# Start-up loads: first x group fetched tile by tile, with gates, clips and biases moved later on the sync queue

A Trainium2 kernel in raw Bass, reviewed for correctness before it was run.

## The reference

~~~python
import numpy as np
import jax
import jax.numpy as jnp
def _softmax(x, axis=-1):
    return jax.nn.softmax(x, axis=axis)
def _gelu(x):
    return jax.nn.gelu(x, approximate=True)
def _silu(x):
    return jax.nn.silu(x)
def _sigmoid(x):
    return jax.nn.sigmoid(x)
def _layernorm(x, axis=-1, eps=1e-05):
    m = jnp.mean(x, axis=axis, keepdims=True)
    v = jnp.var(x, axis=axis, keepdims=True)
    return (x - m) / jnp.sqrt(v + eps)
def _scatter_add(tgt, idx, src, axis=0):
    return tgt.at[idx].add(src)
def _segment_sum(src, seg, n):
    return jax.ops.segment_sum(src, seg, n)
kernel_name = 'mk_flamingo_gated_d1_seqx_r2_54b98f'
def setup_inputs(seed: int=0):
    np.random.seed(seed)
    _w = jnp.asarray
    def _rec_inputs():
        import jax
        import jax.numpy as jnp
        _rk = jax.random.key(seed)
        x = -0.0002928 + 1 * jax.random.normal(jax.random.fold_in(_rk, 1), (32, 256, 512), jnp.float32)
        _lenS = 256 - jax.random.randint(jax.random.fold_in(_rk, 7), (32,), 0, max(1, 256 // 4) + 1, jnp.int32)
        _lenS2 = 256 - jax.random.randint(jax.random.fold_in(_rk, 8), (32,), 0, max(1, 256 // 4) + 1, jnp.int32)
        _ctx_1024P = jax.random.normal(jax.random.fold_in(_rk, 11), (32, 16, 512), jnp.float32)
        _ctx_1024c = jax.random.dirichlet(jax.random.fold_in(_rk, 511), 0.3 * jnp.ones((16,), jnp.float32), (32, 256))
        _ctx_1024t = jnp.einsum('bsk,bkd->bsd', _ctx_1024c, _ctx_1024P)
        _ctx_1024t = _ctx_1024t * jax.lax.rsqrt(jnp.mean(jnp.square(_ctx_1024t)) + 1e-12) * 0.953939
        ctx_1024 = -1.39393e-06 + 0.999914 * (_ctx_1024t + 0.3 * jax.random.normal(jax.random.fold_in(_rk, 611), (32, 256, 512), jnp.float32))
        _g = jax.random.normal(jax.random.fold_in(_rk, 9001), (2, 1), jnp.float32)
        _g = jnp.sign(_g) * jnp.maximum(jnp.abs(_g), 1.0) + (_g == 0) * 1.0
        g_xattn = _g[0]
        g_ffn = _g[1]
        return (x, ctx_1024, g_xattn, g_ffn)
    x, ctx_1024, g_xattn, g_ffn = _rec_inputs()
    def _L0_xattn_setup():
        import jax, jax.numpy as jnp
        import numpy as np
        HEADS = 16
        def _mha(query, key, value, Wq, bq, Wk, bk, Wv, bv, Wo, bo):
            B, S, D = query.shape
            dk = D // HEADS
            def proj(x, W, b):
                y = jnp.einsum('bsd,ed->bse', x, W) + b
                return y.reshape(B, S, HEADS, dk).transpose(0, 2, 1, 3)
            q = proj(query, Wq, bq)
            k = proj(key, Wk, bk)
            v = proj(value, Wv, bv)
            scores = jnp.einsum('bhqd,bhkd->bhqk', q, k) / jnp.sqrt(jnp.asarray(dk, q.dtype))
            p = jax.nn.softmax(scores, axis=-1)
            x = jnp.einsum('bhqk,bhkd->bhqd', p, v)
            x = x.transpose(0, 2, 1, 3).reshape(B, S, D)
            return jnp.einsum('bsd,ed->bse', x, Wo) + bo
        key = jax.random.key(seed)
        ks = jax.random.split(key, 8)
        B, S, D = (2, 1024, 512)
        scale = 1.0 / np.sqrt(D)
        return {'query': jax.random.normal(ks[0], (B, S, D), jnp.float32), 'key': jax.random.normal(ks[1], (B, S, D), jnp.float32), 'value': jax.random.normal(ks[2], (B, S, D), jnp.float32), 'Wq': jax.random.normal(ks[3], (D, D), jnp.float32) * scale, 'bq': jnp.zeros((D,), jnp.float32), 'Wk': jax.random.normal(ks[4], (D, D), jnp.float32) * scale, 'bk': jnp.zeros((D,), jnp.float32), 'Wv': jax.random.normal(ks[5], (D, D), jnp.float32) * scale, 'bv': jnp.zeros((D,), jnp.float32), 'Wo': jax.random.normal(ks[6], (D, D), jnp.float32) * scale, 'bo': jnp.zeros((D,), jnp.float32)}
    _L0_xattn_all = _L0_xattn_setup()
    _L0_xattn_in = {k: v for k, v in _L0_xattn_all.items() if k in ('Wq', 'bq', 'Wk', 'bk', 'Wv', 'bv', 'Wo', 'bo')}
    del _L0_xattn_all
    def _L0_ffn_setup():
        import jax, jax.numpy as jnp
        import numpy as np
        QMAX = 127.0
        def _ste_round(v):
            return v + jax.lax.stop_gradient(jnp.round(v) - v)
        def _act_fake_quant(x, clip_factor):
            scale = jax.nn.sigmoid(clip_factor) * jnp.max(jnp.abs(x)) / QMAX
            return jnp.clip(_ste_round(x / scale), -QMAX - 1.0, QMAX) * scale
        def _weight_fake_quant(w):
            scale = jnp.max(jnp.abs(w), axis=1, keepdims=True) / QMAX
            return jnp.clip(_ste_round(w / scale), -QMAX - 1.0, QMAX) * scale
        key = jax.random.key(seed)
        k1, k2, k3, k4 = jax.random.split(key, 4)
        B, S, H, I = (8, 4096, 512, 1408)
        return {'x': jax.random.normal(k1, (B, S, H), dtype=jnp.float32), 'clip_x': jnp.full((1,), 4.0, dtype=jnp.float32), 'clip_down': jnp.full((1,), 4.0, dtype=jnp.float32), 'w_gate': jax.random.normal(k2, (I, H), dtype=jnp.float32) * 0.02, 'w_up': jax.random.normal(k3, (I, H), dtype=jnp.float32) * 0.02, 'w_down': jax.random.normal(k4, (H, I), dtype=jnp.float32) * 0.02}
    _L0_ffn_all = _L0_ffn_setup()
    _L0_ffn_in = {k: v for k, v in _L0_ffn_all.items() if k in ('clip_x', 'clip_down', 'w_gate', 'w_up', 'w_down')}
    del _L0_ffn_all
    return {'x': x, 'ctx_1024': ctx_1024, 'g_xattn': g_xattn, 'g_ffn': g_ffn, 'L0_xattn_Wq': _L0_xattn_in['Wq'], 'L0_xattn_bq': _L0_xattn_in['bq'], 'L0_xattn_Wk': _L0_xattn_in['Wk'], 'L0_xattn_bk': _L0_xattn_in['bk'], 'L0_xattn_Wv': _L0_xattn_in['Wv'], 'L0_xattn_bv': _L0_xattn_in['bv'], 'L0_xattn_Wo': _L0_xattn_in['Wo'], 'L0_xattn_bo': _L0_xattn_in['bo'], 'L0_ffn_clip_x': _L0_ffn_in['clip_x'], 'L0_ffn_clip_down': _L0_ffn_in['clip_down'], 'L0_ffn_w_gate': _L0_ffn_in['w_gate'], 'L0_ffn_w_up': _L0_ffn_in['w_up'], 'L0_ffn_w_down': _L0_ffn_in['w_down']}
def reference(x, ctx_1024, g_xattn, g_ffn, L0_xattn_Wq, L0_xattn_bq, L0_xattn_Wk, L0_xattn_bk, L0_xattn_Wv, L0_xattn_bv, L0_xattn_Wo, L0_xattn_bo, L0_ffn_clip_x, L0_ffn_clip_down, L0_ffn_w_gate, L0_ffn_w_up, L0_ffn_w_down):
    import jax
    import jax.numpy as jnp
    def _L0_xattn_ref(query, key, value, Wq, bq, Wk, bk, Wv, bv, Wo, bo):
        import jax, jax.numpy as jnp
        import numpy as np
        HEADS = 16
        def _mha(query, key, value, Wq, bq, Wk, bk, Wv, bv, Wo, bo):
            B, S, D = query.shape
            dk = D // HEADS
            def proj(x, W, b):
                y = jnp.einsum('bsd,ed->bse', x, W) + b
                return y.reshape(B, S, HEADS, dk).transpose(0, 2, 1, 3)
            q = proj(query, Wq, bq)
            k = proj(key, Wk, bk)
            v = proj(value, Wv, bv)
            scores = jnp.einsum('bhqd,bhkd->bhqk', q, k) / jnp.sqrt(jnp.asarray(dk, q.dtype))
            p = jax.nn.softmax(scores, axis=-1)
            x = jnp.einsum('bhqk,bhkd->bhqd', p, v)
            x = x.transpose(0, 2, 1, 3).reshape(B, S, D)
            return jnp.einsum('bsd,ed->bse', x, Wo) + bo
        return _mha(query, key, value, Wq, bq, Wk, bk, Wv, bv, Wo, bo)
    def _L0_ffn_ref(x, clip_x, clip_down, w_gate, w_up, w_down):
        import jax, jax.numpy as jnp
        import numpy as np
        QMAX = 127.0
        def _ste_round(v):
            return v + jax.lax.stop_gradient(jnp.round(v) - v)
        def _act_fake_quant(x, clip_factor):
            scale = jax.nn.sigmoid(clip_factor) * jnp.max(jnp.abs(x)) / QMAX
            return jnp.clip(_ste_round(x / scale), -QMAX - 1.0, QMAX) * scale
        def _weight_fake_quant(w):
            scale = jnp.max(jnp.abs(w), axis=1, keepdims=True) / QMAX
            return jnp.clip(_ste_round(w / scale), -QMAX - 1.0, QMAX) * scale
        xq = _act_fake_quant(x, clip_x[0])
        gate = jnp.einsum('bsh,ih->bsi', xq, _weight_fake_quant(w_gate))
        up = jnp.einsum('bsh,ih->bsi', xq, _weight_fake_quant(w_up))
        h = _act_fake_quant(jax.nn.silu(gate) * up, clip_down[0])
        return jnp.einsum('bsi,hi->bsh', h, _weight_fake_quant(w_down))
    x = x + jnp.tanh(g_xattn[0]) * _L0_xattn_ref(_layernorm(x, axis=-1), ctx_1024, ctx_1024, L0_xattn_Wq, L0_xattn_bq, L0_xattn_Wk, L0_xattn_bk, L0_xattn_Wv, L0_xattn_bv, L0_xattn_Wo, L0_xattn_bo)
    x = x + jnp.tanh(g_ffn[0]) * _L0_ffn_ref(_layernorm(x, axis=-1), L0_ffn_clip_x, L0_ffn_clip_down, L0_ffn_w_gate, L0_ffn_w_up, L0_ffn_w_down)
    return x
_drawn_inputs = setup_inputs
def setup_inputs(seed=0):
    import zlib
    import numpy as np
    out = dict(_drawn_inputs(seed))
    spreads = {'L0_xattn_bq': (0.0, 0.44),
     'L0_xattn_bk': (0.0, 0.8),
     'L0_xattn_bv': (0.0, 0.1),
     'L0_xattn_bo': (0.0, 0.1)}
    factors = {}
    for name, (base, spread) in spreads.items():
        noise = np.random.default_rng([zlib.crc32(name.encode()), seed]).standard_normal(out[name].shape)
        drawn = base * np.exp(spread * noise) if base else spread * noise
        out[name] = jnp.asarray(drawn.astype(out[name].dtype))
    for name, factor in factors.items():
        out[name] = (out[name] * factor).astype(out[name].dtype)
    return out
~~~

## The kernel before

This version passed the check below.

Parts that the change does not touch are left out, as marked.

~~~python
from contextlib import ExitStack
import concourse.bass as bass
from concourse import mybir
F32 = mybir.dt.float32
F16 = mybir.dt.float16
I32 = mybir.dt.int32
BF16 = mybir.dt.bfloat16
ALU = mybir.AluOpType
ACT = mybir.ActivationFunctionType
AX_X = mybir.AxisListType.X
RMAX = bass.bass_isa.ReduceOp.max
P = 128
WS = 16.0
QMAX = 127.0
MAGIC = 1.5 * 2.0 ** 23
EPS = 1e-5
NEWTON = 3
RSQRT_BITS = 1597463007.0
HIST = ("hi", "lo")
def gated_block_kernel(nc, x, ctx, g_xattn, g_ffn, Wq, bq, Wk, bk, Wv, bv, Wo, bo,
                       clip_x, clip_down, w_gate, w_up, w_down, out):
    B, S, D = x.shape
    I = w_gate.shape[0]
    H = 16
    DK = D // H
    G = 2 * S
    NG = B * S // G
    NT = G // P
    KC = D // P
    HPC = P // DK
    IC = I // P
    KH = S // P
    NU = H * 2 // 2
    NGR = NU // 2
    assert G == 512 and KC == 4 and NT == 4 and I % P == 0 and KH == 2
    SC = WS * WS
    STK = 6 * 16
    xg = x.rearrange("b s d -> (b s) d").rearrange("(g t p) d -> g p t d", t=NT, p=P)
    cg = ctx.rearrange("b s d -> (b s) d").rearrange("(g t p) d -> g p t d", t=NT, p=P)
    og = out.rearrange("b s d -> (b s) d").rearrange("(g t p) d -> g p t d", t=NT, p=P)
    h_dram = nc.dram_tensor("h_spill", [NG, P, IC * G], F32, kind="Internal").ap()
    qk_dram = nc.dram_tensor("qk_spill", [KC, P, 4, G], F16, kind="Internal").ap()
    wgu_dram = nc.dram_tensor("wgu_turned", [P, 2 * (w_gate.shape[0] // P), x.shape[2]], BF16, kind="Internal").ap()
    wd_dram = nc.dram_tensor("wd_turned", [P, w_gate.shape[0] // P, x.shape[2]], BF16, kind="Internal").ap()
    es = ExitStack()
    with es:
        sem_names = {}
        def sem(name):
            return es.enter_context(nc.semaphore(name))
        def alloc(stack, name, shape, dt):
            return stack.enter_context(nc.sbuf_tensor(name, shape, dt))
# ... lines 52 to 61 left out
        def col(k):
            return small[:, k:k + 1]
        (GX, GF, CX, CD, TGX, TGX256, TGF, M1, M1A, SIGX, SIGD, SX, INVX, M2, M2A, SH, INVH,
         CDN, EX, ED, EX1, ED1, S1, S2, TGX16, SPARE, SPARE2) = range(27)
        p1 = ExitStack()
        xbuf = alloc(p1, "xbuf", [P, NT, D], F32)
        cbuf = alloc(p1, "cbuf", [P, NT, D], F32)
        xh = alloc(p1, "xh", [P, NT, D], F16)
# ... lines 70 to 84 left out
        ndev = alloc(p1, "ndev", [P, NT, D], F32)
        tgbo = alloc(p1, "tgbo", [P, D], F32)
        bvr = alloc(p1, "bvr", [P, 2, KC, P], F16)
        bqk = alloc(p1, "bqk", [P, 3, KC], F32)
        bst = alloc(p1, "bst", [P, NT, 6], F32)
        mv = alloc(p1, "mv", [P, NT, 2], F32)
# ... lines 91 to 125 left out
        pbs = [es.enter_context(nc.psum_tensor(f"bank{n}", [P, 512], F32)) for n in range(4, 8)]
        spair = [es.enter_context(nc.psum_tensor(f"spair{n}", [P, 2, 512], F32)) for n in range(2)]
# ... lines 128 to 131 left out
        ident_ready = sem("ident_ready")
        small_in = sem("small_in")
        bias_in = sem("bias_in")
        tanh_done = sem("tanh_done")
        const_done = sem("const_done")
# ... lines 137 to 143 left out
        w_copied_s = sem("w_copied_s")
        x_in = sem("x_in")
        c_in = sem("c_in")
        x_stats = sem("x_stats")
# ... lines 148 to 242 left out
        hq_ready = sem("hq_ready")
        d_mm = sem("d_mm")
        y_scaled = sem("y_scaled")
        y_ready = sem("y_ready")
        y_out = [sem(f"y_out{n}") for n in range(3)]
        def wait(eng, sem, value, alone=False):
            if isinstance(value, int):
                if value > 0:
                    eng.wait_ge(sem, value)
                return
            eng.wait_ge(sem, value)
            if alone:
                eng.sem_inc(waits_passed, 1)
        block = es.enter_context(nc.Block())
        pr_flat = pr[:, :, :, :, :].rearrange("p a b c q -> p (a b c q)")
        pr_parts = pr_flat[:, NT * D:2 * NT * D].bitcast(F16)
        w_buf = (xres[:, :, :], ndev[:, :, :], v[:, :, :], pr_flat[:, 0:NT * D].rearrange("p (t d) -> p t d", t=NT))
        w_hb = (oh[:, :, :], pr_parts[:, 0:NT * D].rearrange("p (t d) -> p t d", t=NT))
        w_lb = (ol[:, :, :], pr_parts[:, NT * D:2 * NT * D].rearrange("p (t d) -> p t d", t=NT))
        w_nat = [w.rearrange("(t p) d -> p t d", p=P) for w in (Wq, Wk, Wv, Wo)]
        wgu_nat = [w.rearrange("(t p) d -> p t d", p=P) for w in (w_gate, w_up)]
        wd_nat = w_down.rearrange("(c p) i -> p c i", p=P)
        w_turned_b = wf[:, :].bitcast(BF16)
        NPAIR = IC
        NPIECE = NPAIR + KC
        def piece_cols(k):
            return (2 * k, 2 * k + 2) if k < NPAIR else (2 * IC + k - NPAIR, 2 * IC + k - NPAIR + 1)
        def piece_loads(k):
            return 32 * min(k + 1, NPAIR) + 16 * max(k + 1 - NPAIR, 0)
        def piece_turns(k):
            return 32 * min(k + 1, NPAIR) + 48 * max(k + 1 - NPAIR, 0)
        def piece_rounds(k):
            return 2 * min(k + 1, NPAIR) + max(k + 1 - NPAIR, 0)
        def piece_tile(buf, a):
            return buf[:, a * D:a * D + D]
        y_two = yh[:, 0:2 * NT * D].rearrange("p (a t d) -> p a t d", a=2, t=NT)
        work_two = ffn_work[:, :].rearrange("p (a t d) -> p a t d", a=2, t=NT)
        y3 = [y_two[:, 0, :, :], y_two[:, 1, :, :], work_two[:, 1, :, :]]
        r3 = [x2[:, 0, :, :], x2[:, 1, :, :], work_two[:, 0, :, :]]
        KEPT = 6
        NS = NG - KEPT
        ORDER = [NG - 6, NG - 5, NG - 2, NG - 1, NG - 4, NG - 3]
        hq = [w[:, :, :].rearrange("p t d -> p (t d)") for w in (wgT, wuT)]
        KEPT_H = [hk[:, :], yh[:, :], hb[:, 0, :], hb[:, 1, :], hres[:, 0, :], hres[:, 1, :]]
        def h_place(n, par):
            return KEPT_H[ORDER.index(n)] if isinstance(n, int) and n >= NS else hb[:, par, :]
        RING = [KEPT_H[0]] + KEPT_H[2:]
        def h_read(m):
            return KEPT_H[m] if m < KEPT else RING[(m - KEPT) % len(RING)]
        PIECES = [(0, 2), (2, 6), (6, IC)]
        def w_bank(u):
            return spair[(u // 2) % 2][:, u % 2, :] if u < 2 * KC else obank[:, :]
        def x0_bank(t):
            return (obank, *pj)[t]
        def x0_place(t):
            return xT[:, :, :, t * P:t * P + P].rearrange("p k s q -> p s k q")
        def x0_turned(t):
            return x0_bank(t)[:, :].bitcast(F16).rearrange("p (s k q) -> p s k q", s=2, k=KC)
        def by_vector(u):
            return u < 2 * KC and u % 2 == 0
        def copied(u):
            if u < 2 * KC:
                return u // 2 + 1
            return u - KC + 1
        def chunk_side(i, g):
            return (g % KC, g // KC) if i == 0 else (g // 2, g % 2)
        def halves_of(i, c):
            return KC + c + 1 if i == 0 else i * 8 + 2 * c + 2
        LAST = NG - 1
        def chunk_batch(j, g):
            return (g % KC, g // KC) if j == LAST else (g // 2, g % 2)
        def x1_bank(j, t):
            return pj[t % 2] if j == LAST else pj[t % 3]
        def pv_bank(j, g):
            return pj[2] if j == LAST and g % 2 == 1 else obank
        @block.sync
        def _(sp):
            sp.dma_start(xbuf[:, :, :], xg[0]).then_inc(x_in, 16)
            sp.dma_start(small[:, GX:GX + 1], g_xattn.partition_broadcast(P)).then_inc(small_in, 16)
            sp.dma_start(small[:, GF:GF + 1], g_ffn.partition_broadcast(P)).then_inc(small_in, 16)
            sp.dma_start(small[:, CX:CX + 1], clip_x.partition_broadcast(P)).then_inc(small_in, 16)
            sp.dma_start(small[:, CD:CD + 1], clip_down.partition_broadcast(P)).then_inc(small_in, 16)
            sp.dma_start(w_buf[0], w_nat[0]).then_inc(w_in[0], 16)
            sp.dma_start(w_buf[1], w_nat[1]).then_inc(w_in[1], 16)
            sp.dma_start(cbuf[:, :, :], cg[0]).then_inc(c_in, 16)
            for m in range(2, 4):
                sp.dma_start(w_buf[m], w_nat[m]).then_inc(w_in[m], 16)
            def load_x(n):
                wait(sp, x_hi, n * NT, alone=True)
                wait(sp, x_lo, n * NT, alone=True)
                sp.dma_start(xbuf[:, :, :], xg[n]).then_inc(x_in, 16)
            def load_c(n):
                wait(sp, c_hi, n * NT, alone=True)
                wait(sp, c_lo, n * NT, alone=True)
                sp.dma_start(cbuf[:, :, :], cg[n]).then_inc(c_in, 16)
            def turn_x(n):
                wait(sp, qk_mm, n * 8 if n != 1 else KC)
                for t in range(NT):
                    for s, (part, done) in enumerate(((xh, x_hi), (xl, x_lo))):
                        wait(sp, done, n * NT + t + 1, alone=True)
                        sp.dma_start_transpose(xT[:, :, s, t * P:t * P + P], part[:, t, :]).then_inc(xT_in, 16)
            def turn_c(n, par):
                wait(sp, qk_mm, n * 8 - 8, alone=True)
                wait(sp, v_mm, n * NT - NT, alone=True)
                for t in range(NT):
                    for s, (part, done) in enumerate(((ch, c_hi), (cl, c_lo))):
                        wait(sp, done, n * NT + t + 1, alone=True)
                        sp.dma_start_transpose(cT[:, par, :, s, t * P:t * P + P], part[:, t, :]).then_inc(cT_in, 16)
            def spill(i, c):
                wait(sp, qk_lo, halves_of(i, c))
                wait(sp, qk_hi, halves_of(i, c))
                wait(sp, stacked[c], i * STK, alone=True)
                sp.dma_start(qk_dram[c], parts[:, c, :, :]).then_inc(spilled[c], 16)
            def stack(i, j, c):
                wait(sp, spilled[c], i * 16 + 16, alone=True)
                if j is not None:
                    wait(sp, s_mm, j * NU + 4 * c + 4, alone=True)
                heads = qk_dram[c].rearrange("(a r) k t -> r k a t", a=HPC)
                for quad, pick in ((0, (0, 2)), (1, (0, 3)), (2, (1, 2))):
                    for w in range(2):
                        sp.dma_start(stacks[DK * quad:DK * quad + DK, w, HPC * c:HPC * c + HPC, :],
                                     heads[:, pick[w], :, :]).then_inc(stacked[c], 16)
            def mrow(i):
                wait(sp, mT_ready, i + 1, alone=True)
                sp.dma_start(stacks[96:97, 0, :, :].rearrange("o h (r q) -> o (h r) q", q=P),
                             mT[:, :]).then_inc(mrow_in, 16)
            def load_res(j):
                wait(sp, x1_stored, j * 16, alone=True)
                wait(sp, x1_dev, j * NT, alone=True)
                sp.dma_start(xres[:, :, :], xg[j]).then_inc(res_in, 16)
            def store_x1(j):
                wait(sp, x1_ready, j * NT + NT, alone=True)
                sp.dma_start(og[j], xres[:, :, :]).then_inc(x1_stored, 16)
            load_x(1)
            for s, (part, done) in enumerate(((ch, c_hi), (cl, c_lo))):
                for t in range(NT):
                    wait(sp, done, t + 1, alone=True)
                    sp.dma_start_transpose(cT[:, 0, :, s, t * P:t * P + P], part[:, t, :]).then_inc(cT_in, 16)
            load_c(1)
            turn_x(1)
            for c in range(KC):
                spill(0, c)
            stack(0, None, 0)
            turn_c(1, 1)
            stack(0, None, 1)
            wait(sp, stack_ready, 2)
            def load_piece(k):
                wait(sp, fw_out, 16 * k)
                if k < NPAIR:
                    for a in range(2):
                        m, t = (2 * k + a) // IC, (2 * k + a) % IC
                        sp.dma_start(piece_tile(wf, a), wgu_nat[m][:, t, :]).then_inc(fw_in, 16)
                else:
                    sp.dma_start(wf[:, :], wd_nat[:, k - NPAIR, :]).then_inc(fw_in, 16)
            def turn_piece(k):
                wait(sp, fw_int, k + 1)
                if k < NPAIR:
                    for a in range(2):
                        sp.dma_start_transpose(piece_tile(w_turned_b, a).rearrange("p (k q) -> p k q", q=P),
                                               piece_tile(wi, a)).then_inc(fw_turned, 16)
                else:
                    for a, b in ((0, 512), (512, 1024), (1024, I)):
                        sp.dma_start_transpose(w_turned_b[:, a:b].rearrange("p (k q) -> p k q", q=P),
                                               wi[:, a:b]).then_inc(fw_turned, 16)
            def store_piece(k):
# ... lines 408 to 522 left out
        def _(pool):
# ... lines 524 to 536 left out
            def low_x(n, t):
                wait(pool, x_hi, n * NT + t + 1)
                wait(pool, xT_in, n * 128)
                pool.tensor_tensor(xl[:, t, :], xbuf[:, t, :], xh[:, t, :], ALU.subtract).then_inc(x_lo, 1)
            def root(n, which):
                dst, done = ((rstd, x_rstd), (r2, x1_rstd))[which]
# ... lines 543 to 567 left out
            def residual(j, t):
                wait(pool, res_in, j * 16 + 16)
                pool.tensor_tensor(xres[:, t, :], xres[:, t, :], tgbo[:, :], ALU.add).then_inc(res_bias, 1)
            def x1_rstds(j):
                root(j, 1)
# ... lines 573 to 583 left out
                low_c(1, t)
            pool.wait_ge(c_lo, 2 * NT)
            pool.memset(stacks[96:97, 1, :, :], SC).then_inc(stack_ready, 1)
            pool.wait_ge(stack_ready, 2)
            pool.wait_ge(bo_ready, 1)
            def body(j, nxt):
                for g in range(NGR):
                    if nxt is not None:
                        if g < NT:
                            low_c(nxt, g)
                        else:
                            low_x(nxt, g - NT)
                    if g > 0:
                        o_low(j, g - 1)
                    if g == 2 and nxt is not None:
                        x_rstds(nxt)
                    if g >= NT:
                        residual(j, g - NT)
                o_low(j, NGR - 1)
                x1_rstds(j)
            for i in range(1, NG - 1):
                body(i - 1, i + 1)
            body(NG - 2, None)
            body(NG - 1, None)
            pool.partition_all_reduce(small[:, SPARE2:SPARE2 + 1], small[:, S1:S1 + 1], P, RMAX).then_inc(warm, 1)
            pool.wait_ge(warm, 1)
            pool.wait_ge(m2_part, 1)
            pool.partition_all_reduce(small[:, M2A:M2A + 1], small[:, M2:M2 + 1], P, RMAX).then_inc(m2_all, 1)
            def add_res(m):
                wait(pool, r_in[m % 3], 16 * (m // 3) + 16)
                for t in range(NT):
                    wait(pool, y_scaled, m * NT + t + 1)
                    pool.tensor_tensor(y3[m % 3][:, t, :], y3[m % 3][:, t, :], r3[m % 3][:, t, :], ALU.add).then_inc(y_ready, 1)
            for m in range(NG):
                add_res(m)
        @block.scalar
        def _(act):
            def constants():
                act.wait_ge(small_in, 64)
                act.activation(small[:, TGX:TGX + 1], small[:, GX:GX + 1], ACT.Tanh).then_inc(tanh_done, 1)
                act.activation(small[:, TGF:TGF + 1], small[:, GF:GF + 1], ACT.Tanh).then_inc(tanh_done, 1)
                act.activation(small[:, EX:EX + 1], small[:, CX:CX + 1], ACT.Exp, scale=-1.0).then_inc(sig_exp, 1)
                act.activation(small[:, ED:ED + 1], small[:, CD:CD + 1], ACT.Exp, scale=-1.0).then_inc(sig_exp, 1)
            def high_c(n, t):
                if t == 0:
                    wait(act, c_in, n * 16 + 16)
                    wait(act, cT_in, n * 128)
                act.activation(ch[:, t, :], cbuf[:, t, :], ACT.Copy).then_inc(c_hi, 1)
            def high_x(n, t):
                wait(act, x_norm, n * NT + t + 1)
                if t == 0:
                    wait(act, xT_in, n * 128)
                act.activation(xh[:, t, :], xbuf[:, t, :], ACT.Copy).then_inc(x_hi, 1)
            def qk_high(i, g):
                c, w = chunk_side(i, g)
                wait(act, qk_mm, i * 8 + g + 1)
                wait(act, spilled[c], i * 16)
                act.activation(parts[:, c, 2 * w, :], pj[(g + 1) % 3][:, :], ACT.Identity,
                               bias=bqk[:, w, c:c + 1]).then_inc(qk_hi, 1)
            def v_copy(i, t):
                wait(act, v_mm, i * NT + t + 1)
                act.activation(v[:, t, :], pj[(2 + t) % 3][:, :], ACT.Copy, scale=1.0 / WS).then_inc(v_ready, 1)
            def exps(j, u):
                wait(act, s_mm, j * NU + u + 1)
                wait(act, pv_mm, j * NGR + u // 2 - 1 + 2)
                act.activation(pr[:, u % 4, :, :, :].rearrange("p a b q -> p (a b q)"),
                               spair[u % 2][:, :, :].rearrange("p a q -> p (a q)"), ACT.Exp,
                               scale=1.0 / (SC * float(DK) ** 0.5)).then_inc(exp_done, 1)
            def o_high(j, g):
                c, b = chunk_batch(j, g)
                wait(act, norm_done, j * NGR + g + 1)
                wait(act, v_mm, j * NT + NT)
                act.activation(oh[:, c, b * S:b * S + S], o32[:, g % 4, :], ACT.Copy).then_inc(o_hi, 1)
            def mT_copy(i):
                wait(act, mT_mm, i + 1)
                wait(act, mrow_in, i * 16)
                act.activation(mT[:, :], obank[0:H * 2 * KH, 0:P], ACT.Copy, scale=-1.0 / SC).then_inc(mT_ready, 1)
            act.dma_start(bqk[:, 0, :], bq.rearrange("(c p) -> p c", p=P), allow_slow_non_contiguous=True).then_inc(bias_in, 16)
            act.dma_start(bqk[:, 1, :], bk.rearrange("(c p) -> p c", p=P), allow_slow_non_contiguous=True).then_inc(bias_in, 16)
            act.dma_start(bqk[:, 2, :], bv.rearrange("(c p) -> p c", p=P), allow_slow_non_contiguous=True).then_inc(bias_in, 16)
            act.dma_start(tgbo[:, :], bo.partition_broadcast(P)).then_inc(bias_in, 16)
            def w_high(m):
                act.wait_ge(w_in[m], 16)
                wait(act, w_turned, 4 * m - 4)
                act.activation(w_hb[m % 2], w_buf[m], ACT.Copy, scale=WS).then_inc(w_hi, 1)
            def w_copy(u):
                wait(act, w_turned, u + 1)
                act.activation(wT[u // KC][:, u % KC, :, :].rearrange("p a e -> p (a e)"), w_bank(u).bitcast(F16),
                               ACT.Copy).then_inc(w_copied_s, 1)
            def x0_copy(t):
                wait(act, x0_mm, t + 1)
                act.activation(x0_place(t), x0_turned(t), ACT.Copy).then_inc(xT_in, 32)
            for t in range(NT):
                high_x(0, t)
            w_high(0)
            x0_copy(1)
            w_high(1)
            x0_copy(3)
            for t in range(NT):
                high_c(0, t)
            constants()
            w_copy(1)
            w_copy(3)
            w_high(2)
            w_copy(5)
            w_copy(7)
            w_high(3)
            act.wait_ge(const_done, 6)
            qk_high(0, 0)
            qk_high(0, 1)
            qk_high(0, 2)
            w_copy(8)
            qk_high(0, 3)
            w_copy(9)
            for t in range(NT):
                high_x(1, t)
            for g in range(4, 8):
                qk_high(0, g)
                w_copy(6 + g)
                high_c(1, g - 4)
            for t in range(NT):
                v_copy(0, t)
                if t < 2:
                    w_copy(14 + t)
            def piece_round(k, a):
                if k >= NPAIR and a == 1:
                    return
                wait(act, fw_inv, k + 1)
                part = piece_tile(wf, a) if k < NPAIR else wf[:, :]
                at = piece_cols(k)[0] + (a if k < NPAIR else 0)
                act.activation(part, part, ACT.Identity, scale=winv[:, at:at + 1],
                               bias=small[:, S1:S1 + 1]).then_inc(fw_round, 1)
            def body(i, j, nxt):
                mT_copy(j)
                if i is not None:
                    qk_high(i, 0)
                exps(j, 0)
                exps(j, 1)
                if i is not None:
                    qk_high(i, 1)
                for g in range(NGR - 1):
                    exps(j, 2 * g + 2)
                    exps(j, 2 * g + 3)
                    if i is not None and g + 2 < 8:
                        qk_high(i, g + 2)
                    if g > 0:
                        o_high(j, g - 1)
                    if nxt is not None:
                        if g < NT:
                            high_c(nxt, g)
                        else:
                            high_x(nxt, g - NT)
                    if i is not None and g in (4, 5):
                        piece_round(j, g - 4)
                o_high(j, NGR - 2)
                if i is not None:
                    v_copy(i, 0)
                if nxt is not None:
# ... lines 742 to 761 left out
            def x_scale(n, par, t):
                wait(act, f_norm, n * NT + t + 1)
                act.activation(x2[:, par, t, :], x2[:, par, t, :], ACT.Identity, scale=small[:, INVX:INVX + 1],
                               bias=small[:, S1:S1 + 1]).then_inc(f_round, 1)
            def x_round(n, r, par, t):
                x_spread(n, r, par, t)
                x_scale(n, par, t)
            def group(n, par, nxt):
                for t in range(IC):
                    silu(n, par, t)
                    if t < NT and nxt is not None:
                        x_round(*nxt, t)
            for t in range(NT):
                x_spread(0, 0, 0, t)
            act.activation(small[:, SPARE:SPARE + 1], small[:, S1:S1 + 1], ACT.Silu, scale=0.0)
            act.wait_ge(sc_step, 2)
            for t in range(NT):
                x_scale(0, 0, t)
            wait(act, f_turned, 1)
            act.activation(xqT[:, 0, 0:2, :].rearrange("p a e -> p (a e)"), pj[0][:, :].bitcast(BF16),
                           ACT.Copy).then_inc(f_ready, 1)
            act.wait_ge(sc_step, 3)
            group(0, 0, (1, 0, 1))
            group(1, 1, (2, 1, 0))
            with act.Fori(1, NS // 2) as i:
                group(2 * i, 0, (2 * i + 1, i, 1))
                group(2 * i + 1, 1, (2 * i + 2, i + 1, 0))
            for n in range(NS, NG):
                group(n, n % 2, (n + 1, (n + 1) // 2, (n + 1) % 2) if n + 1 < NG else None)
            act.wait_ge(sc_step, 6)
            def h_round(m):
                if m >= KEPT:
                    wait(act, h_in[(m - KEPT) % len(RING)], 16 * ((m - KEPT) // len(RING)) + 16)
                act.activation(h_read(m), h_read(m), ACT.Identity, scale=small[:, INVH:INVH + 1],
                               bias=small[:, S1:S1 + 1]).then_inc(hr_done, 1)
            for k, (a, b) in enumerate(PIECES):
                part = h_read(0)[:, a * G:b * G]
                act.activation(part, part, ACT.Identity, scale=small[:, INVH:INVH + 1],
                               bias=small[:, S1:S1 + 1]).then_inc(hr_done if b == IC else hr_first, 1)
            for m in range(1, NG):
                h_round(m)
        @block.vector
        def _(dve):
            dve.memset(onesP[:, :], 1.0 / WS).then_inc(ones_ready, 1)
            dve.memset(ones32[:, :], 1.0).then_inc(ones_ready, 1)
            dve.memset(small[:, S1:S1 + 1], MAGIC).then_inc(ones_ready, 1)
            def constants():
                dve.wait_ge(tanh_done, 2)
                dve.wait_ge(bias_in, 64)
                dve.tensor_scalar(small[:, TGX256:TGX256 + 1], small[:, TGX:TGX + 1], 1.0 / SC, None,
                                  ALU.mult).then_inc(const_done, 1)
                dve.tensor_scalar(tgbo[:, :], tgbo[:, :], small[:, TGX:TGX + 1], None, ALU.mult).then_inc(const_done, 1)
                dve.tensor_scalar(bqk[:, 0:2, :], bqk[:, 0:2, :], WS, None, ALU.mult).then_inc(const_done, 1)
                dve.tensor_scalar(small[:, TGX16:TGX16 + 1], small[:, TGX:TGX + 1], 1.0 / WS, None, ALU.mult).then_inc(const_done, 1)
                dve.wait_ge(sig_exp, 2)
                for a, b in ((EX, EX1), (ED, ED1)):
                    dve.tensor_scalar(small[:, b:b + 1], small[:, a:a + 1], 1.0, None, ALU.add).then_inc(const_done, 1)
                dve.wait_ge(const_done, 6)
                for a, b in ((EX1, SIGX), (ED1, SIGD)):
                    dve.reciprocal(small[:, b:b + 1], small[:, a:a + 1]).then_inc(const_done, 1)
            def weight_parts(m):
                dve.wait_ge(w_hi, m + 1)
                wait(dve, w_turned, 4 * m - 4)
                dve.scalar_tensor_tensor(out=w_lb[m % 2], in0=w_buf[m], scalar=WS,
                                         in1=w_hb[m % 2], op0=ALU.mult, op1=ALU.subtract).then_inc(w_lo, 1)
            def w_copy(u):
                wait(dve, w_turned, u + 1)
                dve.tensor_copy(wT[u // KC][:, u % KC, :, :].rearrange("p a e -> p (a e)"),
                                w_bank(u).bitcast(F16)).then_inc(w_copied_v, 1)
            def guess(n, which):
                src, moments = ((mv, x_mv), (mv2, x1_mv))[which]
                wait(dve, moments, n * NT + NT)
                dve.tensor_scalar(ve[:, which, :], src[:, :, 1], EPS, None, ALU.add).then_inc(var_eps[which], 1)
                wait(dve, var_eps[which], n + 1)
                dve.tensor_scalar(rt[:, which, :].bitcast(I32), ve[:, which, :].bitcast(I32), -0.5, RSQRT_BITS,
                                  ALU.mult, ALU.add).then_inc(guessed[which], 1)
            def x_tile_stats(n, t):
                wait(dve, x_in, n * 16 + 16)
                dve.bn_stats(bst[:, t, :], xbuf[:, t, :]).then_inc(x_stats, 1)
            def x_moments(n):
                for t in range(NT):
                    wait(dve, x_stats, n * NT + t + 1, alone=True)
                    dve.bn_aggr(mv[:, t, :], bst[:, t, :]).then_inc(x_mv, 1)
                guess(n, 0)
            def x_prep_stats(n):
                for t in range(NT):
                    x_tile_stats(n, t)
                x_moments(n)
            def x_norm_tile(n, t):
                if t == 0:
                    wait(dve, x_rstd, n + 1)
                    wait(dve, x_mv, n * NT + NT)
                dve.tensor_scalar(xbuf[:, t, :], xbuf[:, t, :], mv[:, t, 0:1], rstd[:, t:t + 1],
                                  ALU.subtract, ALU.mult).then_inc(x_norm, 1)
            def x_prep_norm(n):
                for t in range(NT):
                    x_norm_tile(n, t)
            def qk_low(i, g):
                c, w = chunk_side(i, g)
                wait(dve, qk_hi, i * 8 + g + 1)
                dve.scalar_tensor_tensor(out=parts[:, c, 2 * w + 1, :], in0=pj[(g + 1) % 3][:, :], scalar=bqk[:, w, c:c + 1],
                                         in1=parts[:, c, 2 * w, :], op0=ALU.add, op1=ALU.subtract).then_inc(qk_lo, 1)
            def norm(j, g):
                wait(dve, pv_mm, j * NGR + g + 1 + 2)
                if g >= 4:
                    wait(dve, o_hi, j * NGR + g - 3)
                    wait(dve, o_lo, j * NGR + g - 3)
                bank = pv_bank(j, g)
                dve.transpose(sT[:, :], bank[:, S:2 * S]).then_inc(sums_turned, 1)
                wait(dve, sums_turned, j * NGR + g + 1)
                dve.reciprocal(rT[:, :], sT[:, 0:S:32]).then_inc(recip_done, 1)
                wait(dve, recip_done, j * NGR + g + 1)
                dve.transpose(rs[:, g % 2, :].rearrange("p (b e) -> p b e", e=32),
                              rT[:, :].unsqueeze(2).to_broadcast([P, S // 32, 32])).then_inc(recip_spread, 1)
                wait(dve, recip_spread, j * NGR + g + 1)
                dve.tensor_tensor(o32[:, g % 4, :], bank[:, 0:S], rs[:, g % 2, :], ALU.mult).then_inc(norm_done, 1)
            def key_max(i, u):
                c, b, half = u // 4, (u // 2) % 2, u % 2
                h = HPC * c + 2 * half
                wait(dve, max_mm, i * NU + u + 1)
                dve.tensor_reduce(mx[:, h:h + 2, b, :], spair[u % 2][:, :, :].rearrange("p a (q k) -> p a q k", q=KH),
                                  AX_X, ALU.max).then_inc(max_done, 1)
            def value_bias():
                for c in range(KC):
                    dve.tensor_scalar(bvr[:, 0, c, :], ones32[:, :], bqk[:, 2, c:c + 1], None, ALU.mult).then_inc(bv_hi, 1)
                for c in range(KC):
                    wait(dve, bv_hi, c + 1)
                    dve.scalar_tensor_tensor(out=bvr[:, 1, c, :], in0=ones32[:, :], scalar=bqk[:, 2, c:c + 1],
                                             in1=bvr[:, 0, c, :], op0=ALU.mult, op1=ALU.subtract).then_inc(bv_lo, 1)
            def output_bias():
                wait(dve, bo_mm, 1)
                dve.scalar_tensor_tensor(out=tgbo[:, :], in0=obank[:, :], scalar=small[:, TGX16:TGX16 + 1], in1=tgbo[:, :],
                                         op0=ALU.mult, op1=ALU.add).then_inc(bo_ready, 1)
            def x1_tile(j, t):
                wait(dve, o_mm, j * NT + t + 1)
                wait(dve, res_bias, j * NT + t + 1)
                dve.scalar_tensor_tensor(out=xres[:, t, :], in0=x1_bank(j, t)[:, :],
                                         scalar=small[:, TGX256:TGX256 + 1], in1=xres[:, t, :],
                                         op0=ALU.mult, op1=ALU.add).then_inc(x1_ready, 1)
            def x1_tile_stats(j, t):
                wait(dve, x1_ready, j * NT + t + 1)
                dve.bn_stats(bst2[:, t, :], xres[:, t, :]).then_inc(x1_stats, 1)
            def x1_measure(j):
                for t in range(NT):
                    wait(dve, x1_stats, j * NT + t + 1, alone=True)
                    dve.bn_aggr(mv2[:, t, :], bst2[:, t, :]).then_inc(x1_mv, 1)
                guess(j, 1)
            def x1_shifts(j):
                wait(dve, x1_rstd, j + 1)
                wait(dve, x1_mv, j * NT + NT)
                at = bass.ds(j * NT, NT)
                dve.scalar_tensor_tensor(out=shift2[:, at], in0=mv2[:, :, 0], scalar=-1.0, in1=r2[:, :],
                                         op0=ALU.mult, op1=ALU.mult)
                dve.tensor_copy(rstd2[:, at], r2[:, :])
            def x1_spread(j, t):
# ... lines 917 to 1462 left out
_INS = ['x', 'ctx_1024', 'g_xattn', 'g_ffn', 'L0_xattn_Wq', 'L0_xattn_bq', 'L0_xattn_Wk', 'L0_xattn_bk',
        'L0_xattn_Wv', 'L0_xattn_bv', 'L0_xattn_Wo', 'L0_xattn_bo', 'L0_ffn_clip_x', 'L0_ffn_clip_down',
        'L0_ffn_w_gate', 'L0_ffn_w_up', 'L0_ffn_w_down']
def kernel(**inputs):
# ... lines 1467 to 1472 left out
    for name in _INS:
        a = _np.ascontiguousarray(inputs[name])
        arrays[f"in_{name}_dram"] = a
        args.append(nc.dram_tensor(f"in_{name}_dram", a.shape, _mybir.dt.from_np(a.dtype), kind="ExternalInput").ap())
    shape = _np.shape(inputs['x'])
    out = nc.dram_tensor("out_0_dram", shape, _mybir.dt.float32, kind="ExternalOutput").ap()
# ... lines 1479 to 1482 left out
~~~

## The change

The change shortens the start of the kernel by letting statistics on the first x group begin before the whole group has arrived. The load of `xg[0]` is cut into four tile loads, and `x_tile_stats` for group 0 waits only for as many tiles as it needs. The small gate and clip loads and the bias loads, which are wanted later, move behind the large x, weight and context loads on the sync queue. This also frees the scalar queue of DMA issue at the start.

~~~diff
--- before.py
+++ after.py
@@ -316,18 +316,23 @@
         def pv_bank(j, g):
             return pj[2] if j == LAST and g % 2 == 1 else obank
         @block.sync
         def _(sp):
-            sp.dma_start(xbuf[:, :, :], xg[0]).then_inc(x_in, 16)
-            sp.dma_start(small[:, GX:GX + 1], g_xattn.partition_broadcast(P)).then_inc(small_in, 16)
-            sp.dma_start(small[:, GF:GF + 1], g_ffn.partition_broadcast(P)).then_inc(small_in, 16)
-            sp.dma_start(small[:, CX:CX + 1], clip_x.partition_broadcast(P)).then_inc(small_in, 16)
-            sp.dma_start(small[:, CD:CD + 1], clip_down.partition_broadcast(P)).then_inc(small_in, 16)
+            for t in range(NT):
+                sp.dma_start(xbuf[:, t, :], xg[0][:, t, :]).then_inc(x_in, 16)
             sp.dma_start(w_buf[0], w_nat[0]).then_inc(w_in[0], 16)
             sp.dma_start(w_buf[1], w_nat[1]).then_inc(w_in[1], 16)
             sp.dma_start(cbuf[:, :, :], cg[0]).then_inc(c_in, 16)
             for m in range(2, 4):
                 sp.dma_start(w_buf[m], w_nat[m]).then_inc(w_in[m], 16)
+            sp.dma_start(small[:, GX:GX + 1], g_xattn.partition_broadcast(P)).then_inc(small_in, 16)
+            sp.dma_start(small[:, GF:GF + 1], g_ffn.partition_broadcast(P)).then_inc(small_in, 16)
+            sp.dma_start(small[:, CX:CX + 1], clip_x.partition_broadcast(P)).then_inc(small_in, 16)
+            sp.dma_start(small[:, CD:CD + 1], clip_down.partition_broadcast(P)).then_inc(small_in, 16)
+            sp.dma_start(bqk[:, 0, :], bq.rearrange("(c p) -> p c", p=P), allow_slow_non_contiguous=True).then_inc(bias_in, 16)
+            sp.dma_start(bqk[:, 1, :], bk.rearrange("(c p) -> p c", p=P), allow_slow_non_contiguous=True).then_inc(bias_in, 16)
+            sp.dma_start(bqk[:, 2, :], bv.rearrange("(c p) -> p c", p=P), allow_slow_non_contiguous=True).then_inc(bias_in, 16)
+            sp.dma_start(tgbo[:, :], bo.partition_broadcast(P)).then_inc(bias_in, 16)
             def load_x(n):
                 wait(sp, x_hi, n * NT, alone=True)
                 wait(sp, x_lo, n * NT, alone=True)
                 sp.dma_start(xbuf[:, :, :], xg[n]).then_inc(x_in, 16)
@@ -657,12 +662,8 @@
             def mT_copy(i):
                 wait(act, mT_mm, i + 1)
                 wait(act, mrow_in, i * 16)
                 act.activation(mT[:, :], obank[0:H * 2 * KH, 0:P], ACT.Copy, scale=-1.0 / SC).then_inc(mT_ready, 1)
-            act.dma_start(bqk[:, 0, :], bq.rearrange("(c p) -> p c", p=P), allow_slow_non_contiguous=True).then_inc(bias_in, 16)
-            act.dma_start(bqk[:, 1, :], bk.rearrange("(c p) -> p c", p=P), allow_slow_non_contiguous=True).then_inc(bias_in, 16)
-            act.dma_start(bqk[:, 2, :], bv.rearrange("(c p) -> p c", p=P), allow_slow_non_contiguous=True).then_inc(bias_in, 16)
-            act.dma_start(tgbo[:, :], bo.partition_broadcast(P)).then_inc(bias_in, 16)
             def w_high(m):
                 act.wait_ge(w_in[m], 16)
                 wait(act, w_turned, 4 * m - 4)
                 act.activation(w_hb[m % 2], w_buf[m], ACT.Copy, scale=WS).then_inc(w_hi, 1)
@@ -835,9 +836,9 @@
                 wait(dve, var_eps[which], n + 1)
                 dve.tensor_scalar(rt[:, which, :].bitcast(I32), ve[:, which, :].bitcast(I32), -0.5, RSQRT_BITS,
                                   ALU.mult, ALU.add).then_inc(guessed[which], 1)
             def x_tile_stats(n, t):
-                wait(dve, x_in, n * 16 + 16)
+                wait(dve, x_in, n * 16 + 64 if n > 0 else t * 16 + 16)
                 dve.bn_stats(bst[:, t, :], xbuf[:, t, :]).then_inc(x_stats, 1)
             def x_moments(n):
                 for t in range(NT):
                     wait(dve, x_stats, n * NT + t + 1, alone=True)
~~~

## The check

The check is the build for the chip, then a run in the instruction-level simulator with its race detector on. The run must end, and the outputs must be finite and agree with the reference within bounds. The ways it can end:

A. it passes
B. a data race: two accesses to the same memory (SBUF, PSUM or DRAM) that nothing orders, a PSUM bank conflict among them
C. a semaphore race: a wait that different increments can meet, or an increment or clear that is not ordered with a wait and can change what the wait sees
D. deadlock or hang: instructions wait on each other for ever, whether the build finds the cycle, the simulator stops, or the run times out
E. NaN or inf turns up in an output or on the way
F. wrong values: finite, but they differ from the reference by more than the check allows
G. a read of memory that was never written or still holds another tile's data, or an access out of bounds
H. the build refuses the kernel: no space, an operand or instruction that the hardware rules do not allow, or a check of the builder such as low-precision accumulation
I. the chip stops the program with an error

## The review, before the run

**First-group x load (least trusted).** Four DMAs are issued back to back with no wait between them: `sp.dma_start(xbuf[:, t, :], xg[0][:, t, :]).then_inc(x_in, 16)`. All four increment the one semaphore `x_in`. The reader is `wait(dve, x_in, n * 16 + 64 if n > 0 else t * 16 + 16)`, so the four `bn_stats` wait for 16, 32, 48 and 64.

The total is right, but only the wait for 64 names a unique set of increments. While all four DMAs are in flight, `x_in >= 16` can be met by tile 1's increment. It can also be met by a mixture, such as ten engine completions of tile 0 and six of tile 1.

The Trainium skill's DMA page says that a DMA's 16 is the sum of up to 16 engines finishing independently. It says that two in-flight DMAs sharing a semaphore can satisfy a wait before the earlier one has landed, and it asks for one semaphore per in-flight slot. Issue order on the SP queue does not close this, because the same page says completion is not FIFO per issuing engine. So `bn_stats(bst[:, 0, :], xbuf[:, 0, :])` is not ordered after the write of `xbuf[:, 0, :]`. The same holds for t = 1 and t = 2.

The rest of the visible kernel keeps to that rule. There is `w_in[m]` per weight, `spilled[c]` and `stacked[c]` per chunk, `r_in[m % 3]` and `h_in[...]` per slot. `small_in` and `bias_in` are shared but waited only at their full 64. The old `x_in` had one DMA in flight at a time: `load_x(n)` waits for `x_hi` and `x_lo` at `n * NT`, which follow all statistics of the previous group. The changed code is the first visible place that waits on a partial sum.

**Later groups of x.** Group 0 contributes 64 and each later group 16. For n = 1 the wait is 1·16 + 64 = 80 = 64 + 16, and n = 2 gives 96. `load_x(1)` is behind `x_hi >= 4` and `x_lo >= 4`, which lie behind the wait for 64. These waits are unambiguous.

**Type of `n`.** The expression `n > 0` needs a Python integer. The visible attention loop on Pool is unrolled with `range`, and helpers compare `i == 0` and `j == LAST`, so `n` should be static here.

**Gate and clip loads.** They write distinct columns of `small`. `act.wait_ge(small_in, 64)` still waits for all four. The vector memset writes `S1`, another column. Safe.

**Bias loads.** They move from the scalar queue to SP with the same destinations and increments. `dve.wait_ge(bias_in, 64)` covers all four before `bqk` or `tgbo` is scaled, and `act.wait_ge(const_done, 6)` covers `qk_high`. Safe.

**Deadlock.** Every moved DMA is issued before the first wait on SP, which is inside `load_x(1)`. `high_x(0, t)` needs the statistics and root, not the constants. No cycle appears.

**Shapes and bounds.** `xg[0]` is `[p, t, d]`, so `[:, t, :]` is `[128, 512]`, matching `xbuf[:, t, :]`. The four slices cover the buffer, so nothing is left unwritten.

**Numerics and PSUM.** No arithmetic, bank or matmul flag changes. If the simulator happens to land the tiles in order, the values are unchanged, so the ordering fault should show in the race detector rather than in the output.

The detector could name the unordered read of `xbuf` instead of the ambiguous wait. The wait comes first and is the direct fault.

Chances: A 0.17, B 0.12, C 0.65, D 0.02, E 0.005, F 0.01, G 0.01, H 0.01, I 0.005.

Forecast: C

## The result

The version failed with a semaphore race.

~~~text
SemaphoreRace: DVE (I-6614) waits for semaphore $118 x_in >= 16, which can be met by SP (I-52) (incremented it to 16) and also by SP (I-55) (incremented it to 64): on hardware the wait may pass after either.
~~~

## The repair

A later version passed the same check. Against the failing version:

~~~diff
--- before.py
+++ after.py
@@ -136,18 +136,19 @@
         const_done = sem("const_done")
         stack_ready = sem("stack_ready")
         w_in = [sem(f"w_in{n}") for n in range(4)]
         ones_ready = sem("ones_ready")
         w_hi = sem("w_hi")
         w_lo = sem("w_lo")
         w_turned = sem("w_turned")
         w_copied_v = sem("w_copied_v")
         w_copied_s = sem("w_copied_s")
+        x0_in = [sem(f"x0_in{t}") for t in range(NT)]
         x_in = sem("x_in")
         c_in = sem("c_in")
         x_stats = sem("x_stats")
         x_mv = sem("x_mv")
         x_rstd = sem("x_rstd")
         var_eps = [sem("x_var_eps"), sem("x1_var_eps")]
         guessed = [sem("x_rstd_guessed"), sem("x1_rstd_guessed")]
         newton = [sem("x_newton"), sem("x1_newton")]
         x_norm = sem("x_norm")
@@ -312,19 +313,19 @@
         def chunk_batch(j, g):
             return (g % KC, g // KC) if j == LAST else (g // 2, g % 2)
         def x1_bank(j, t):
             return pj[t % 2] if j == LAST else pj[t % 3]
         def pv_bank(j, g):
             return pj[2] if j == LAST and g % 2 == 1 else obank
         @block.sync
         def _(sp):
             for t in range(NT):
-                sp.dma_start(xbuf[:, t, :], xg[0][:, t, :]).then_inc(x_in, 16)
+                sp.dma_start(xbuf[:, t, :], xg[0][:, t, :]).then_inc(x0_in[t], 16)
             sp.dma_start(w_buf[0], w_nat[0]).then_inc(w_in[0], 16)
             sp.dma_start(w_buf[1], w_nat[1]).then_inc(w_in[1], 16)
             sp.dma_start(cbuf[:, :, :], cg[0]).then_inc(c_in, 16)
             for m in range(2, 4):
                 sp.dma_start(w_buf[m], w_nat[m]).then_inc(w_in[m], 16)
             sp.dma_start(small[:, GX:GX + 1], g_xattn.partition_broadcast(P)).then_inc(small_in, 16)
             sp.dma_start(small[:, GF:GF + 1], g_ffn.partition_broadcast(P)).then_inc(small_in, 16)
             sp.dma_start(small[:, CX:CX + 1], clip_x.partition_broadcast(P)).then_inc(small_in, 16)
             sp.dma_start(small[:, CD:CD + 1], clip_down.partition_broadcast(P)).then_inc(small_in, 16)
@@ -831,19 +832,22 @@
                                 w_bank(u).bitcast(F16)).then_inc(w_copied_v, 1)
             def guess(n, which):
                 src, moments = ((mv, x_mv), (mv2, x1_mv))[which]
                 wait(dve, moments, n * NT + NT)
                 dve.tensor_scalar(ve[:, which, :], src[:, :, 1], EPS, None, ALU.add).then_inc(var_eps[which], 1)
                 wait(dve, var_eps[which], n + 1)
                 dve.tensor_scalar(rt[:, which, :].bitcast(I32), ve[:, which, :].bitcast(I32), -0.5, RSQRT_BITS,
                                   ALU.mult, ALU.add).then_inc(guessed[which], 1)
             def x_tile_stats(n, t):
-                wait(dve, x_in, n * 16 + 64 if n > 0 else t * 16 + 16)
+                if n == 0:
+                    wait(dve, x0_in[t], 16)
+                else:
+                    wait(dve, x_in, n * 16)
                 dve.bn_stats(bst[:, t, :], xbuf[:, t, :]).then_inc(x_stats, 1)
             def x_moments(n):
                 for t in range(NT):
                     wait(dve, x_stats, n * NT + t + 1, alone=True)
                     dve.bn_aggr(mv[:, t, :], bst[:, t, :]).then_inc(x_mv, 1)
                 guess(n, 0)
             def x_prep_stats(n):
                 for t in range(NT):
                     x_tile_stats(n, t)
~~~

## Which parts matter

Each of these was run through the same check:

- only the part of the repair at lines 145 to 145 (from `x_in = sem("x_in")`) of the failing version: failed with a semaphore race, as before
- the repair without its part at lines 321 to 321 (from `sp.dma_start(xbuf[:, t, :], xg[0][:, t, :]).then_inc(x_in, 16)`) of the failing version: deadlocked ("DeadlockException: Deadlock detected! / simulate(): machine quiescent with 32 timeline(s) still parked — deadlock: /   core 0 I-11063: parked on SemWait { wait: SyncWait { sync_type: semaphore, id: 134, ant_name: Some("x_hi"), wait_mode: sem_ge_imm, wait_value: Some(1), wait_reg: None }, receive_overhead_ns: 12 }")
- the repair without its part at lines 840 to 840 (from `wait(dve, x_in, n * 16 + 64 if n > 0 else t * 16 + 16)`) of the failing version: deadlocked ("DeadlockException: Deadlock detected! / simulate(): machine quiescent with 32 timeline(s) still parked — deadlock: /   core 0 I-11063: parked on SemWait { wait: SyncWait { sync_type: semaphore, id: 134, ant_name: Some("x_hi"), wait_mode: sem_ge_imm, wait_value: Some(1), wait_reg: None }, receive_overhead_ns: 12 }")

## Why

**The fault.** In the failing version the sync engine issues four loads in a row, with no wait between them, onto one semaphore:

`sp.dma_start(xbuf[:, t, :], xg[0][:, t, :]).then_inc(x_in, 16)`

The vector engine reads the tiles behind partial sums of that semaphore:

`wait(dve, x_in, n * 16 + 64 if n > 0 else t * 16 + 16)`

For group 0 the waits are 16, 32, 48 and 64. For group 1 the value is 1·16 + 64 = 80, so a wait for 16 can only be the one for n = 0, t = 0. This is the wait the tool names.

The tool counted the increments in the order it saw them. `SP (I-52)` took `x_in` to 16 and `SP (I-55)` took it to 64. By count these are the first and last of the four loads, t = 0 and t = 3. All four are in flight together, with no wait between them, and all raise the one `x_in`. The first 16 can come from any one of them or, on the chip, where a DMA's 16 is added up as its engines finish, from several together, so the wait can pass while tile 0 has not landed. The wait therefore does not stand for "tile 0 is in `xbuf`". The waits for 32 and 48 have the same weakness. The wait for 64 needs all four loads and has no such choice.

**The repair.** It has three linked pieces:

- `x0_in = [sem(f"x0_in{t}") for t in range(NT)]` makes one semaphore per tile.
- The load of tile t now ends in `.then_inc(x0_in[t], 16)`.
- `x_tile_stats` waits on `x0_in[t]` at 16 for group 0. For later groups it waits on `x_in` at `n * 16`.

Each `x0_in[t]` is raised by one DMA only, so its 16 has one meaning. This is a cure and not a silencing, because the wait for tile t now follows exactly the load of tile t. The offset 64 had to go as well: group 0 no longer adds to `x_in`, so `load_x(1)` takes it from 0 to 16, which is what n = 1 waits for.

**What the runs of parts show.** The declaration alone leaves the semaphore race. Each of the other two pieces is needed:

- *Without the changed load.* In the vector engine's code the wait on `x0_in[0]` stands before the first `bn_stats`. The only lines that would raise `x0_in` are the loads at the head of the sync block, and they still raise `x_in`. The vector engine waits for ever, group 0 is never normalised, and `x_hi` never reaches 1.
- *Without the changed wait.* In the vector engine's code the wait for `x_in >= 16` stands before the statistics of tile 0. In the sync block the first line that still raises `x_in` is the load in `load_x(1)`, behind `wait(sp, x_hi, n * NT, alone=True)` with value 4. `x_hi` needs `x_norm`, which needs those statistics. The vector engine waits for the sync engine's load, and the sync engine waits for work that follows the vector engine's wait.

Both runs stop with a waiter on `x_hi` at 1, which agrees with this. The engine of I-11063 is not stated.

**Not involved.** The moved gate, clip and bias loads stay where the change put them, and the repaired version passes. `small_in` and `bias_in` are also shared by four DMAs each, but the waits shown ask for the full 64.

**Not settled.** The evidence does not show why the tool names I-55 rather than I-53 or I-54, or whether the read of `xbuf` would have been reported as a data race too. Waiting for 64 before every group-0 tile would probably also remove the ambiguity, at the loss of the early start (not run).

## On a chip

Yes, it can do harm. The Trainium skill's DMA page says that two in-flight DMAs sharing a semaphore can fill an earlier wait's count before that transfer has landed, and reports stale partitions seen on trn2 for this reason. Here `bn_stats` could read part of `xbuf[:, t, :]` before it arrives and give wrong mean and variance for group 0; no chip run of this kernel is shown.

## The review in hindsight

The review was right in both cause and letter. The deciding step was to ask of each wait value which increments can add up to it: "only the wait for 64 names a unique set of increments". It then compared this with the old code, where one `x_in` load was in flight at a time, and with `small_in` and `bias_in`, which are shared but waited at their full sum.

It also foresaw that the detector might name the unordered read of `xbuf` instead, and gave a reason for ranking the wait first. The tool's message confirms that ranking. The clearing of the moved loads held too, since they remain in the version that passed. No real flaw shows in the review.

## What to carry to other kernels

When one load is split into several so that work can start early, give each piece its own semaphore if any reader waits for fewer than all pieces. Where several DMAs issued with no wait between them share a semaphore, check that the wait asks for the full sum of their increments; a partial sum does not say which DMA has landed, and issue order on one queue does not settle it. When increments move to new semaphores, change the waits in the same edit and recompute the offsets of later trips, since either half alone deadlocked here.
